# Block 1's depthwise 5x5 stage on the tensor engine: two channel sets per pass, with the matching PSUM evacuation and q reordering

A Trainium2 kernel in raw Bass, reviewed for correctness before it was run.

## The reference

~~~python
import numpy as np
import jax
import jax.numpy as jnp
def _softmax(x, axis=-1):
    return jax.nn.softmax(x, axis=axis)
def _gelu(x):
    return jax.nn.gelu(x, approximate=True)
def _silu(x):
    return jax.nn.silu(x)
def _sigmoid(x):
    return jax.nn.sigmoid(x)
def _layernorm(x, axis=-1, eps=1e-05):
    m = jnp.mean(x, axis=axis, keepdims=True)
    v = jnp.var(x, axis=axis, keepdims=True)
    return (x - m) / jnp.sqrt(v + eps)
def _scatter_add(tgt, idx, src, axis=0):
    return tgt.at[idx].add(src)
def _segment_sum(src, seg, n):
    return jax.ops.segment_sum(src, seg, n)
kernel_name = 'mk_conv_preact_d2_conv_nchw512_r4_0d3fc5'
def setup_inputs(seed: int=0):
    np.random.seed(seed)
    _w = jnp.asarray
    def _rec_inputs():
        import jax
        import jax.numpy as jnp
        _gk = jax.random.key(seed)
        x = -0.000125 + 0.9999 * jax.random.normal(jax.random.fold_in(_gk, 1), (16, 128, 16, 16), jnp.float32)
        return x
    x = _rec_inputs()
    def _L0_conv_setup():
        import jax, jax.numpy as jnp
        import numpy as np
        B, DIM, H, W = (16, 128, 16, 16)
        HEADS, DH = (8, 16)
        INNER = HEADS * DH
        EPS = 1e-05
        def chan_ln(x, g):
            mean = jnp.mean(x, axis=1, keepdims=True)
            var = jnp.var(x, axis=1, keepdims=True)
            return (x - mean) * jax.lax.rsqrt(var + EPS) * g[None, :, None, None]
        def depthwise3x3(x, w):
            return jax.lax.conv_general_dilated(x, w, window_strides=(1, 1), padding='SAME', feature_group_count=x.shape[1], dimension_numbers=('NCHW', 'OIHW', 'NCHW'))
        key = jax.random.key(seed)
        ks = jax.random.split(key, 8)
        def w(k, shape, scale=0.05):
            return jax.random.normal(k, shape, dtype=jnp.float32) * scale
        return {'fmap': jax.random.normal(ks[0], (B, DIM, H, W), dtype=jnp.float32), 'g_norm': jnp.ones((DIM,), jnp.float32), 'q_w1': w(ks[1], (INNER, DIM)), 'q_dw': w(ks[2], (INNER, 1, 3, 3)), 'k_w1': w(ks[3], (INNER, DIM)), 'k_dw': w(ks[4], (INNER, 1, 3, 3)), 'v_w1': w(ks[5], (INNER, DIM)), 'v_dw': w(ks[6], (INNER, 1, 3, 3)), 'out_w': w(ks[7], (DIM, INNER)), 'g_out': jnp.ones((DIM,), jnp.float32)}
    _L0_conv_all = _L0_conv_setup()
    _L0_conv_in = {k: v for k, v in _L0_conv_all.items() if k in ('g_norm', 'q_w1', 'q_dw', 'k_w1', 'k_dw', 'v_w1', 'v_dw', 'out_w', 'g_out')}
    del _L0_conv_all
    def _L1_conv_setup():
        import jax, jax.numpy as jnp
        from jax import lax
        import numpy as np
        DIM = 8
        BN_EPS = 1e-05
        ATT_EPS = 1e-15
        key = jax.random.key(seed)
        ks = jax.random.split(key, 6)
        B, C, H, W = (2, 128, 32, 32)
        total_dim = 128
        c3 = 3 * total_dim
        x = jax.random.normal(ks[0], (B, C, H, W), dtype=jnp.float32)
        w_qkv = jax.random.normal(ks[1], (c3, C), dtype=jnp.float32) * 0.02
        w_dw = jax.random.normal(ks[2], (c3, 1, 5, 5), dtype=jnp.float32) * 0.05
        w_pw = jax.random.normal(ks[3], (c3, 8, 1, 1), dtype=jnp.float32) * 0.1
        w_proj = jax.random.normal(ks[4], (128, 2 * total_dim), dtype=jnp.float32) * 0.02
        bn_gamma = jnp.ones((128,), jnp.float32)
        bn_beta = jnp.zeros((128,), jnp.float32)
        bn_mean = jnp.zeros((128,), jnp.float32)
        bn_var = jnp.ones((128,), jnp.float32)
        return {'x': x, 'w_qkv': w_qkv, 'w_dw': w_dw, 'w_pw': w_pw, 'w_proj': w_proj, 'bn_gamma': bn_gamma, 'bn_beta': bn_beta, 'bn_mean': bn_mean, 'bn_var': bn_var}
    _L1_conv_all = _L1_conv_setup()
    _L1_conv_in = {k: v for k, v in _L1_conv_all.items() if k in ('w_qkv', 'w_dw', 'w_pw', 'w_proj', 'bn_gamma', 'bn_beta', 'bn_mean', 'bn_var')}
    del _L1_conv_all
    return {'x': x, 'L0_conv_g_norm': _L0_conv_in['g_norm'], 'L0_conv_q_w1': _L0_conv_in['q_w1'], 'L0_conv_q_dw': _L0_conv_in['q_dw'], 'L0_conv_k_w1': _L0_conv_in['k_w1'], 'L0_conv_k_dw': _L0_conv_in['k_dw'], 'L0_conv_v_w1': _L0_conv_in['v_w1'], 'L0_conv_v_dw': _L0_conv_in['v_dw'], 'L0_conv_out_w': _L0_conv_in['out_w'], 'L0_conv_g_out': _L0_conv_in['g_out'], 'L1_conv_w_qkv': _L1_conv_in['w_qkv'], 'L1_conv_w_dw': _L1_conv_in['w_dw'], 'L1_conv_w_pw': _L1_conv_in['w_pw'], 'L1_conv_w_proj': _L1_conv_in['w_proj'], 'L1_conv_bn_gamma': _L1_conv_in['bn_gamma'], 'L1_conv_bn_beta': _L1_conv_in['bn_beta'], 'L1_conv_bn_mean': _L1_conv_in['bn_mean'], 'L1_conv_bn_var': _L1_conv_in['bn_var']}
def reference(x, L0_conv_g_norm, L0_conv_q_w1, L0_conv_q_dw, L0_conv_k_w1, L0_conv_k_dw, L0_conv_v_w1, L0_conv_v_dw, L0_conv_out_w, L0_conv_g_out, L1_conv_w_qkv, L1_conv_w_dw, L1_conv_w_pw, L1_conv_w_proj, L1_conv_bn_gamma, L1_conv_bn_beta, L1_conv_bn_mean, L1_conv_bn_var):
    import jax
    import jax.numpy as jnp
    def _L0_conv_ref(fmap, g_norm, q_w1, q_dw, k_w1, k_dw, v_w1, v_dw, out_w, g_out):
        import jax, jax.numpy as jnp
        import numpy as np
        B, DIM, H, W = (16, 128, 16, 16)
        HEADS, DH = (8, 16)
        INNER = HEADS * DH
        EPS = 1e-05
        def chan_ln(x, g):
            mean = jnp.mean(x, axis=1, keepdims=True)
            var = jnp.var(x, axis=1, keepdims=True)
            return (x - mean) * jax.lax.rsqrt(var + EPS) * g[None, :, None, None]
        def depthwise3x3(x, w):
            return jax.lax.conv_general_dilated(x, w, window_strides=(1, 1), padding='SAME', feature_group_count=x.shape[1], dimension_numbers=('NCHW', 'OIHW', 'NCHW'))
        scale = DH ** (-0.5)
        x = chan_ln(fmap, g_norm)
        def proj(w1, dw):
            t = jnp.einsum('bcxy,oc->boxy', x, w1)
            return depthwise3x3(t, dw)
        q, k, v = (proj(q_w1, q_dw), proj(k_w1, k_dw), proj(v_w1, v_dw))
        def split_heads(t):
            b = t.shape[0]
            t = t.reshape(b, HEADS, DH, H * W)
            return t.transpose(0, 1, 3, 2).reshape(b * HEADS, H * W, DH)
        q, k, v = map(split_heads, (q, k, v))
        q = jax.nn.softmax(q, axis=-1) * scale
        k = jax.nn.softmax(k, axis=-2)
        ctx = jnp.einsum('bnd,bne->bde', k, v)
        out = jnp.einsum('bnd,bde->bne', q, ctx)
        out = out.reshape(B, HEADS, H * W, DH).transpose(0, 1, 3, 2)
        out = out.reshape(B, INNER, H, W)
        out = jax.nn.silu(out)
        out = jnp.einsum('bcxy,oc->boxy', out, out_w)
        return chan_ln(out, g_out)
    def _L1_conv_ref(x, w_qkv, w_dw, w_pw, w_proj, bn_gamma, bn_beta, bn_mean, bn_var):
        import jax, jax.numpy as jnp
        from jax import lax
        import numpy as np
        DIM = 8
        BN_EPS = 1e-05
        ATT_EPS = 1e-15
        B, C, H, W = x.shape
        dn = ('NCHW', 'OIHW', 'NCHW')
        qkv = jnp.einsum('bchw,oc->bohw', x, w_qkv)
        y = lax.conv_general_dilated(qkv, w_dw, (1, 1), [(2, 2), (2, 2)], feature_group_count=w_dw.shape[0], dimension_numbers=dn)
        y = lax.conv_general_dilated(y, w_pw, (1, 1), [(0, 0), (0, 0)], feature_group_count=w_pw.shape[0] // w_pw.shape[1], dimension_numbers=dn)
        mqkv = jnp.concatenate([qkv, y], axis=1)
        N = H * W
        mqkv = mqkv.reshape(B, -1, 3 * DIM, N)
        q = jax.nn.relu(mqkv[:, :, :DIM])
        k = jax.nn.relu(mqkv[:, :, DIM:2 * DIM])
        v = mqkv[:, :, 2 * DIM:]
        v = jnp.pad(v, ((0, 0), (0, 0), (0, 1), (0, 0)), constant_values=1.0)
        vk = jnp.einsum('bhdn,bhen->bhde', v, k)
        out = jnp.einsum('bhde,bhen->bhdn', vk, q)
        out = out[:, :, :-1] / (out[:, :, -1:] + ATT_EPS)
        out = out.reshape(B, -1, H, W)
        out = jnp.einsum('bchw,oc->bohw', out, w_proj)
        inv = bn_gamma / jnp.sqrt(bn_var + BN_EPS)
        out = out * inv[None, :, None, None] + (bn_beta - bn_mean * inv)[None, :, None, None]
        return out
    def _gn(v, G=32, eps=1e-05):
        B_, C_, H_, W_ = v.shape
        g = v.reshape(B_, G, C_ // G, H_, W_)
        m = jnp.mean(g, axis=(2, 3, 4), keepdims=True)
        s = jnp.var(g, axis=(2, 3, 4), keepdims=True)
        return ((g - m) / jnp.sqrt(s + eps)).reshape(v.shape)
    def _ln_c(v, eps=1e-06):
        m = jnp.mean(v, axis=1, keepdims=True)
        s = jnp.var(v, axis=1, keepdims=True)
        return (v - m) / jnp.sqrt(s + eps)
    def _ln_t(v, eps=1e-05):
        m = jnp.mean(v, axis=-1, keepdims=True)
        s = jnp.var(v, axis=-1, keepdims=True)
        return (v - m) / jnp.sqrt(s + eps)
    def _to_tokens(v):
        B_, C_, H_, W_ = v.shape
        return v.reshape(B_, C_, H_ * W_).transpose(0, 2, 1)
    def _from_tokens(t, like):
        B_, C_, H_, W_ = like.shape
        return t.transpose(0, 2, 1).reshape(B_, C_, H_, W_)
    x = x + _L0_conv_ref(_gn(x), L0_conv_g_norm, L0_conv_q_w1, L0_conv_q_dw, L0_conv_k_w1, L0_conv_k_dw, L0_conv_v_w1, L0_conv_v_dw, L0_conv_out_w, L0_conv_g_out)
    x = x + _L1_conv_ref(_gn(x), L1_conv_w_qkv, L1_conv_w_dw, L1_conv_w_pw, L1_conv_w_proj, L1_conv_bn_gamma, L1_conv_bn_beta, L1_conv_bn_mean, L1_conv_bn_var)
    return x
_drawn_inputs = setup_inputs
def setup_inputs(seed=0):
    import zlib
    import numpy as np
    out = dict(_drawn_inputs(seed))
    spreads = {'L0_conv_g_norm': (1.0, 0.6),
     'L0_conv_g_out': (1.0, 0.6),
     'L1_conv_bn_gamma': (1.0, 0.6),
     'L1_conv_bn_beta': (0.0, 0.338),
     'L1_conv_bn_mean': (0.0, 0.1),
     'L1_conv_bn_var': (1.0, 0.6)}
    factors = {'L0_conv_q_w1': 8.0,
     'L0_conv_q_dw': 8.0,
     'L0_conv_k_w1': 8.0,
     'L0_conv_k_dw': 8.0,
     'L1_conv_w_qkv': 7.312,
     'L1_conv_w_dw': 8.0,
     'L1_conv_w_pw': 8.0,
     'L1_conv_w_proj': 7.686}
    for name, (base, spread) in spreads.items():
        noise = np.random.default_rng([zlib.crc32(name.encode()), seed]).standard_normal(out[name].shape)
        drawn = base * np.exp(spread * noise) if base else spread * noise
        out[name] = jnp.asarray(drawn.astype(out[name].dtype))
    for name, factor in factors.items():
        out[name] = (out[name] * factor).astype(out[name].dtype)
    return out
~~~

## The kernel before

This version passed the check below.

Parts that the change does not touch are left out, as marked.

~~~python
from contextlib import ExitStack
import concourse.bass as bass
from concourse import mybir
F32 = mybir.dt.float32
F32R = mybir.dt.float32r
I32 = mybir.dt.int32
ALU = mybir.AluOpType
ACT = mybir.ActivationFunctionType
AX = mybir.AxisListType
P = 128
C = 128
B, HH, WW = 16, 16, 16
NPOS = HH * WW
PAIRS = B // 2
PC = 2 * NPOS
XL, XH = 4, 4
CG = 8
NG = 3 * C // CG
GT = C // CG
NQ = 4
QC = C // NQ
NS = NG // 2
TS = GT // 2
HC = C // 2
UC = NS * CG
US = 256
CHUNK = 8
NC = NS // CHUNK
XQ = 4
QN = B * HH // XQ
GR = (0, 0), (0, 1), (1, 0), (1, 1)
VARIANT = 1, 0, 0, 2
# ... lines 33 to 36 left out
PITCH = 8
PAD = 16
FRONT1 = 11
X_BANKS = 0, 1, 3
SETS_AHEAD = 2
GN1 = ((0, 2, 8), (2, 5, 10), (5, 8, 13))
KV_AT = 320
TSLOTS = 4
EPS = 1e-5
ATT_EPS = 1e-15
RSQRT_MAGIC = 1595932665.0
N0, N1 = -0.703952253, 0.703952253 * 2.38924456
H0, H1, H2 = 0.375, -1.25, 1.875
def conv_blocks_kernel(nc, x, g_norm, q_w1, q_dw, k_w1, k_dw, v_w1, v_dw, out_w, g_out,
                       w_qkv, w_dw, w_pw, w_proj, bn_gamma, bn_beta, bn_mean, bn_var, out):
    ctx = ExitStack()
    with ctx:
        def sb(name, shape, dt=F32):
            return ctx.enter_context(nc.sbuf_tensor(name, shape, dt))
        def sem(name):
            return ctx.enter_context(nc.semaphore(name))
# ... lines 58 to 70 left out
        rows0 = nc.dram_tensor("tap_rows0", (CG, n0), F32).ap()
        rows1 = nc.dram_tensor("tap_rows1", (CG, n1), F32).ap()
# ... lines 73 to 113 left out
        with nc.sbuf_tensor("cin", [P, NC, XH, XQ, CHUNK, QN], F32) as cin:
# ... lines 115 to 120 left out
        banks = ctx.enter_context(nc.psum_tensor("bank", [P, 8, 512], F32))
# ... lines 122 to 212 left out
        def by_quarter(t):
            return t.rearrange("p (h e) -> p h e", h=NQ)
        def quad(n):
            return slice(QC * n, QC * (n + 1))
        def heads_q(n):
            return cpos[0][:, :, :, quad(n)].rearrange("p i x (h d) -> p (i x) h d", d=HD0)
        def over_heads(t, n):
            return t[:, n].unsqueeze(3).broadcast_to([P, PAIRS * XL, 2, HD0])
        def half(n):
            return slice(HC * n, HC * (n + 1))
        def kv_sums(n):
# ... lines 224 to 227 left out
        def blocks(t):
            return t.rearrange("p (x c) -> p x c", c=QC)
        def odd_quads(queue, g, r, to, q, done):
            frm = to - 1 if r == 0 else (to + 1) % XH
            queue.dma_start(cin[quad(2 * g + r), :, to, q], cin[quad(2 * g + 1 - r), :, frm, q]).then_inc(done, 16)
        def both_odd_quads(queue, g, r, c):
            to, frm = (cin[quad(2 * g + n), c, :, XQ - 1] for n in (r, 1 - r))
            queue.dma_start(to[:, 1:4:2], frm[:, 2::-2] if r else frm[:, 0:3:2]).then_inc(s_db[c], 16)
        @block.sync
        def _(sp):
# ... lines 238 to 244 left out
            def spread(rows, ks, done):
                size = NS * ks * PITCH
                for g in range(2):
                    for r in range(2):
                        for l in range(XL):
                            o = PAD + g * size + ks // 2 - 2 - l + 4 * (1 - r)
                            at = QC * (2 * g + r) + CG * l
                            sp.dma_start(taps[at:at + CG, 0:size], rows[:, o:o + size]).then_inc(done, 16)
            def odd_quads_of_block(b):
                for q in range(XQ - 1):
# ... lines 255 to 279 left out
        def _(pool):
# ... lines 281 to 325 left out
            def band(n, ks, weight):
                if n >= TSLOTS:
                    pool.wait_ge(s_grp, n - TSLOTS + 1)
                src = taps[:, 0:NS * ks * PITCH].rearrange("p (s k n) -> p s k n", s=NS, k=ks)[:, n % NS]
                dst = tband[:, n % TSLOTS, 0:ks * 3 * QC].rearrange("p (k v z) -> p k v z", k=ks, v=3)[:, :, 0]
# ... lines 331 to 356 left out
            def mask_v(i, ready, values=None):
# ... lines 358 to 361 left out
                last.then_inc(ready, 1)
            pool.wait_ge(s_ce, NS)
            for step in range(PAIRS + 4):
                if step < PAIRS:
# ... lines 366 to 370 left out
            for i in range(PAIRS):
                pool.wait_ge(s_vr, 2 * (i + 1))
                pool.wait_ge(s_cx, PAIRS) if i < 2 else pool.wait_ge(s_kv, i - 1)
                mask_v(i, s_v1, ring_b[:, i % 2, :])
                if i == 2:
# ... lines 376 to 379 left out
            for n in range(TSLOTS, NS):
                band1(n)
            pool.wait_ge(s_ce, 2 * NS)
            for i in range(1, PAIRS):
                pool.wait_ge(s_kv, PAIRS + i - 1)
                mask_v(i, s_v1)
        @block.scalar
        def _(act):
# ... lines 388 to 391 left out
            for t, w in enumerate((q_dw, k_dw, v_dw)):
                n = GT * K0 * K0
                act.dma_start(dwst0[:, t * n:(t + 1) * n].rearrange("c (g k) -> c g k", g=GT),
                              w.rearrange("(g c) a h w -> c g (a h w)", c=CG)).then_inc(s_dw, 16)
            act.dma_start(dwst1.rearrange("c (g k) -> c g k", g=NG),
                          w_dw.rearrange("(g c) a h w -> c g (a h w)", c=CG)).then_inc(s_dw, 16)
            act.dma_start(staging[:, 4 * C:7 * C].rearrange("p (t c) -> p t c", t=3),
                          w_qkv.rearrange("(t p) c -> p t c", t=3)).then_inc(s_w, 16)
# ... lines 400 to 408 left out
            a.mul(owt[:, :], bank[0][:, 3 * C:4 * C], 0.5).then_inc(s_wte, 1)
            def normed(n, src, dst):
                act.wait_ge(s_ln, n + 1)
                for xl in range(XL):
# ... lines 413 to 447 left out
            def edges(n, ks):
                act.wait_ge(s_tn, n + 1)
                dst = tband[:, n % TSLOTS, 0:ks * 3 * QC].rearrange("p (k v z) -> p k v z", k=ks, v=3)
                for e in range(2):
                    last = a.activation(dst[:, :, 1 + e], dst[:, :, 0], ACT.Copy, scale=row_edge[:, e:e + 1])
                last.then_inc(s_tb, 1)
            act.wait_ge(s_mask, 1)
            for n in range(TSLOTS):
# ... lines 456 to 462 left out
            for g in range(2):
                a.copy(pw[half(g), :, :].rearrange("p (t s) o -> p t s o", t=3),
                       bank[5][half(g), 0:3 * C].rearrange("p (s g t o) -> p g t s o", s=TS, g=2, t=3)[:, g])
            a.copy(wpt[:, :, :].rearrange("p t c -> p (t c)"), bank[6][:, 0:2 * C]).then_inc(s_wte, 1)
            def residual(i):
# ... lines 468 to 472 left out
            for n in range(NS):
                if n >= TSLOTS:
                    edges(n, K0)
                if 4 <= n < 4 + PAIRS:
# ... lines 477 to 499 left out
            def tanh(i):
                act.wait_ge(s_o, i + 1)
                if i >= 2:
                    act.wait_ge(s_pr, i - 1)
                a.activation(ring_d[:, i % 2, :], bank[4][:, :], ACT.Tanh, scale=0.5).then_inc(s_th, 1)
            def z_normed(i):
                if i >= 2:
                    act.wait_ge(s_zt, i - 1)
                normed(PAIRS + i, bank[5 + i % 2][:, :], ring_e[:, i % 2, :])
            def xg1(i):
                act.wait_ge(s_gn, 3 + [i < i1 for i0, i1, _ in GN1].index(True))
                act.wait_ge(s_kt, PAIRS) if i < 2 else act.wait_ge(s_qkv, 2 * (PAIRS + i - 1))
                if i >= 2:
                    act.wait_ge(s_qp, i - 1)
                for b in range(2):
                    n = 2 * i + b
                    last = a.activation(image(ring_a[:, i % 2, :], b), image(xres[:, i, :], b),
                                        ACT.Identity, scale=gn_s[:, n:n + 1], bias=gn_b[:, n:n + 1])
                last.then_inc(s_xg1, 1)
            def front1(i):
                act.wait_ge(s_cx, PAIRS) if i < 2 else act.wait_ge(s_kv, i - 1)
                act.wait_ge(s_o, PAIRS) if i < 2 else act.wait_ge(s_v1, i - 1)
                for n in range(2):
                    act.wait_ge(s_cin, 2 * (PAIRS + i) + n + 1)
                    at = slice(n * PC // 2, (n + 1) * PC // 2)
                    ps = unit(n)
                    a.activation(ring_c[:, i % 2, at].rearrange("p (l c) -> p l c", l=XL),
                                 ps[:, :, HC:2 * HC], ACT.Relu)
                    a.copy(ring_b[:, i % 2, at].rearrange("p (l c) -> p l c", l=XL),
                           ps[:, :, 2 * HC:3 * HC]).then_inc(s_vr, 1)
            def raw_q_out(i):
                act.wait_ge(s_qp, i + 1)
                act.wait_ge(s_pr, PAIRS) if i < 2 else act.wait_ge(s_num, i - 1)
                a.activation(ring_d[:, i % 2, :].rearrange("p (b n y) -> p b n y", b=2, y=HH),
                             bank[4][:, :].rearrange("p (n y b) -> p b n y", b=2, y=HH), ACT.Relu).then_inc(s_q1, 1)
            def q_out1(n):
                act.wait_ge(s_qt1, n + 1)
                act.wait_ge(s_num, PAIRS + n - 1)
                a.activation(ring_d[:, n % 2, :].rearrange("p (b n y) -> p b n y", b=2, y=HH),
                             bank[3][:, :].rearrange("p (n y b) -> p b n y", b=2, y=HH), ACT.Relu).then_inc(s_qc1, 1)
            def half_out(i):
                act.wait_ge(s_ot, i + 1)
                a.copy(half0[:, i, :], bank[7][:, :]).then_inc(s_half, 1)
            for step in range(FRONT1 + PAIRS + 4):
                if 0 <= step - 3 < PAIRS:
                    tanh(step - 3)
                if 0 <= step - 1 < PAIRS:
                    q_out(step - 1)
                if 0 <= step - 5 < PAIRS:
                    z_normed(step - 5)
                if 0 <= step - 1 < PAIRS:
                    k_out(step - 1)
                if step < PAIRS:
                    k_exp(step)
                n = step - FRONT1
                if 0 <= n + 1 < PAIRS:
                    xg1(n + 1)
                if 0 <= n - 4 < PAIRS:
                    half_out(n - 4)
                if 0 <= n < PAIRS:
                    front1(n)
                    raw_q_out(n)
                if n == PAIRS - 1:
                    last_odd_quads(1)
                if 0 <= n - 4 < TSLOTS:
                    edges(NS + n - 4, K1)
            def k_relu(i):
                if i == 0:
                    act.wait_ge(s_ce, NS + 2 * TS)
                k = cpos[1][:, i].rearrange("p x c -> p (x c)")
                a.activation(k, k, ACT.Relu).then_inc(s_k1, 1)
            for n in range(TSLOTS, NS):
                edges(NS + n, K1)
                if n >= 2 * TS + TSLOTS:
                    k_relu(n - 2 * TS - TSLOTS)
            for i in range(PAIRS - TSLOTS, PAIRS):
                k_relu(i)
            for i in range(PAIRS):
                last = a.activation(xres[:, i, :], xres[:, i, :], ACT.Identity, bias=bn_bias[:, :])
            last.then_inc(s_xb, 1)
            def half1_out(i):
# ... lines 581 to 583 left out
                a.copy(half1[:, i % 2, :], bank[7][:, :]).then_inc(s_half, 1)
            act.wait_ge(s_grp, 2 * NS)
            for step in range(PAIRS + 3):
                if 0 <= step - 2 < PAIRS:
# ... lines 588 to 591 left out
        def _(dve):
            v = nc.vector
            links = [0]
            def link(ins, meanwhile=None):
# ... lines 596 to 600 left out
                dve.wait_ge(s_chain, n)
            def rsqrt(dst, var, n, work=None):
                w, y, t = newt[:, 0, 0:n], newt[:, 1, 0:n], newt[:, 2, 0:n]
                link(v.tensor_scalar(w, var, EPS, None, ALU.add), work)
# ... lines 605 to 611 left out
                link(v.tensor_tensor(t, t, w, ALU.mult), work)
                link(v.scalar_tensor_tensor(out=dst, in0=t, scalar=N0 * H2, in1=y, op0=ALU.add, op1=ALU.mult), work)
            def tap_rows():
                dve.wait_ge(s_dw, 16 * 4)
                dve.wait_ge(s_zero, 1)
                rows = zrow0[:, PAD:PAD + NG * K0 * PITCH].rearrange("c (g s k n) -> c g s k n", g=2, s=NS, k=K0)
                src = dwst0.rearrange("c (s g k n) -> c g s k n", s=NS, g=2, k=K0)
                for g in range(2):
                    last = v.tensor_copy(rows[:, g, :, :, 0:K0], src[:, g, :, :, ::-1])
                last.then_inc(s_z0, 1)
                dve.wait_ge(s_zero, 2)
# ... lines 623 to 664 left out
            def gn_scale(c, b0, n, ps, work=None):
# ... lines 666 to 668 left out
                v.scalar_tensor_tensor(out=gn_b[:, b0:b0 + n], in0=gtmp[:, 0, 0:n], scalar=-1.0,
                                       in1=gn_s[:, b0:b0 + n], op0=ALU.mult, op1=ALU.mult).then_inc(s_gn, 1)
            def tile_stats(n, src, xl):
                if xl == 0:
                    if n >= 1:
                        dve.wait_ge(s_lmv, n)
                    dve.wait_ge(s_xgt, n + 1) if n < PAIRS else dve.wait_ge(s_pr, n - PAIRS + 1)
                return v.bn_stats(lstats[:, xl, :], tile(src, xl))
            def moments(n, src, work, begun=0):
                for xl in range(begun, XL):
                    last = tile_stats(n, src, xl)
                link(last, work)
                if n >= 2:
# ... lines 682 to 687 left out
            def conv_in(n, i, ps):
                o = i % 2 * QN // 2
                v.transpose(cin[:, :, 2 * n, i // 2, :, o:o + QN // 2],
                            ps[:, :, 0:UC].rearrange("p l (s c) -> p s l c", c=CG)).then_inc(s_cin, 1)
            def x_stats(b0, b1):
                for b in range(b0, b1):
                    if b % 4 == 0:
                        dve.wait_ge(s_x[b // 4], 16)
                    last = v.bn_stats(gstats[:, b, :], xin[:, b * NPOS:(b + 1) * NPOS])
                return last
            link(x_stats(0, B // 2))
            gn_aggregate(0, 0, B // 2)
            gn_variance(0, 0, B // 2, bank[7])
            gn_scale(0, 0, B // 2, bank[7])
            dve.wait_ge(s_gn, 1)
            v.tensor_scalar(image3(ring_a[:, 0, :], 1), natural(xin[:, NPOS:2 * NPOS]), gn_s[:, 1:2], gn_b[:, 1:2],
                            ALU.mult, ALU.add).then_inc(s_xg0, 1)
            tap_rows()
            for step in range(PAIRS + 3):
                work = []
                if 0 <= step - 3 < PAIRS:
                    def convert(n, i=step - 3):
                        dve.wait_ge(s_qkv, 2 * i + n + 1)
                        conv_in(n, i, unit(2 + n))
                    work = [lambda n=n: convert(n) for n in range(2)]
                if step < PAIRS:
                    moments(step, bank[X_BANKS[step % 3]][:, :], None)
                for left in work:
                    left()
                if step == 0:
                    link(x_stats(B // 2, B))
                    gn_aggregate(1, B // 2, B // 2)
                if step == 1:
                    gn_variance(1, B // 2, B // 2, bank[7])
                if step == 2:
                    gn_scale(1, B // 2, B // 2, bank[7])
                    dve.wait_ge(s_ident, 1)
                    small_masks()
                    fold_batchnorm()
            def conv_out(n):
                dve.wait_ge(s_grp, n + 1)
                for q in range(2):
                    g = 2 * (n % TS) + q
                    last = v.transpose(cpos[n % NS // TS][:, :, :, g * CG:(g + 1) * CG],
                                       bank[2 * (n % 4) + q][:, 0:B * HH])
                last.then_inc(s_ce, 1)
            def q_max(n):
                dve.wait_ge(s_ce, 2 * n + 2)
                v.tensor_reduce(qmax[:, n], heads_q(n), op=ALU.max, axis=AX.X).then_inc(s_qm, 1)
            def q_sum(n):
                dve.wait_ge(s_qe, n + 1)
                link(v.tensor_reduce(qsum[:, n], heads_q(n), op=ALU.add, axis=AX.X))
                v.reciprocal(qsum[:, n], qsum[:, n]).then_inc(s_qr, 1)
            def k_max(i):
                dve.wait_ge(s_kq, i + 1)
                v.tensor_reduce(kneg[:, 2 * i:2 * i + 2],
                                bank[0][:, :].rearrange("p (n y b) -> p b n y", b=2, y=HH),
                                op=ALU.max, axis=AX.XY, negate=True).then_inc(s_kn, 1)
            dve.wait_ge(s_r0, 16)
            dve.wait_ge(s_r1, 16)
            for n in range(NS):
                conv_out(n)
                if n % 2 == 1 and n // 2 < NQ:
                    q_max(n // 2)
                m = n - 9
                if m >= 0 and m % 2 == 0 and m // 2 < NQ:
                    q_sum(m // 2)
            k_max(0)
            def ctx_mask(i):
                dve.wait_ge(s_ke, i + 1)
                link(v.reciprocal(krec[:, 2 * i:2 * i + 2], ksum[:, 2 * i:2 * i + 2]))
                dve.wait_ge(s_cx, i + 1)
                if i >= 2:
                    dve.wait_ge(s_o, i - 1)
                for b in range(2):
                    last = v.scalar_tensor_tensor(
                        out=by_quarter(ctxm[:, i % 2, b, 0:C]), in0=over_quarters(bank[3][:, b * QC:(b + 1) * QC]),
                        scalar=krec[:, 2 * i + b:2 * i + b + 1], in1=by_quarter(mask16[:, :]),
                        op0=ALU.mult, op1=ALU.mult)
                last.then_inc(s_cm, 1)
            def silu(i):
                dve.wait_ge(s_th, i + 1)
                v.scalar_tensor_tensor(out=ring_d[:, i % 2, :], in0=ring_d[:, i % 2, :], scalar=1.0,
                                       in1=bank[4][:, :], op0=ALU.add, op1=ALU.mult).then_inc(s_sl, 1)
            def x1(i):
                dve.wait_ge(s_zt, i + 1)
                dve.wait_ge(s_xp, i + 1)
# ... lines 775 to 784 left out
            def kv_mask(n):
                dve.wait_ge(s_kv, n + 1)
                dve.wait_ge(s_o, PAIRS) if n < 2 else dve.wait_ge(s_num, n - 1)
                kv, size = kv_sums(n), [P, 2, NQ, QC]
                v.tensor_tensor(ctxm[:, n % 2, :, 0:C].rearrange("p b (h e) -> p b h e", h=NQ),
                                kv[:, :, 0:QC].unsqueeze(2).broadcast_to(size),
                                by_quarter(mask8[:, :]).unsqueeze(1).broadcast_to(size), ALU.mult)
                v.tensor_tensor(ctxm[:, n % 2, :, C:C + NH1],
                                mask8[:, :].rearrange("p (h d) -> p h d", d=HD1)[:, :, 0].unsqueeze(1).broadcast_to([P, 2, NH1]),
                                kv[:, :, QC:QC + 1].broadcast_to([P, 2, NH1]), ALU.mult).then_inc(s_kvm, 1)
            def attn_div(n):
                dve.wait_ge(s_num, n + 1)
                dve.wait_ge(s_zt, PAIRS) if n < 2 else dve.wait_ge(s_ot, n - 1)
                s = n % 2
                tiles = [bank[5 + b][:, 0:2 * (C + NH1)].rearrange("p (j c) -> p j c", j=2) for b in range(2)]
# ... lines 800 to 809 left out
            for step in range(FRONT1 + PAIRS + 1):
                work = []
                n = step - FRONT1
                if 0 <= step - 6 < PAIRS:
                    work.append(lambda: x1(step - 6))
                begun = 0
                for c, (i0, i1, at) in enumerate(GN1[:2]):
# ... lines 817 to 853 left out
            for n in range(NS, 2 * NS):
                conv_out(n)
            dve.wait_ge(s_ce, 2 * NS)
            dve.wait_ge(s_kv, PAIRS - 1)
            for b in range(2):
# ... lines 859 to 878 left out
        def _(pe):
            t_ = nc.tensor
            def transposes(dst, src):
                for xl in range(XL):
                    last = t_.transpose(tile(dst, xl), src(xl), ident[:, :])
                return last
            def product(dst, stationary, moving, start=True, stop=True):
                return t_.matmul(dst, stationary, moving, start=start, stop=stop, skip_group_check=True)
            def gn_mean(c, k, b0, n, ps):
                pe.wait_ge(s_gnv, 2 * c + k + 1)
                product(ps[:, B * k:B * k + n], mean4[:, :], gmv[:, b0:b0 + n, k]).then_inc(s_gnp, 1)
            def units(n, rows, w, n0):
                for l in range(XL):
                    for g in range(2):
                        for r in range(2):
                            x = (XL * (2 * n + r) - 2 + l) % WW
                            at = x % XL * P + x // XL * QC
                            o = l % 2 * US
                            last = product(bank[n0 + 2 * n + l // 2][quad(2 * g + r), o:o + UC], rows[:, at:at + QC],
                                           w[:, :].rearrange("p (s g c) -> p g s c", g=2, c=CG)[:, g])
                return last
            pe.wait_ge(s_const, 1)
# ... lines 901 to 923 left out
                    i = step
                    pe.wait_ge(s_xg, i + 1)
                    if i == 0:
                        pe.wait_ge(s_xg0, 1)
                    if i >= 3:
                        pe.wait_ge(s_nrm, i - 2)
                    transposes(bank[X_BANKS[i % 3]], lambda xl: tile(ring_a[:, i % 2, :], xl)).then_inc(s_xgt, 1)
                if step - 3 in (0, PAIRS - 2):
                    front_units(step - 3)
                if 0 <= step - 2 < PAIRS:
                    back(step - 2)
                if 0 <= step - 3 < PAIRS and step - 3 not in (0, PAIRS - 2):
                    front_units(step - 3)
                if step == 1:
                    gn_mean(1, 0, B // 2, B // 2, bank[7])
                if step == 2:
                    gn_mean(1, 1, B // 2, B // 2, bank[7])
            pe.wait_ge(s_nrm, PAIRS)
            pe.wait_ge(s_bnw, 1)
            pe.wait_ge(s_w, 16 * 8)
            pe.wait_ge(s_cin, 2 * PAIRS)
            for n in range(3):
                t_.transpose(tile(bank[4], n), wst[4 + n], ident[:, :])
            for n in range(3):
                product(tile(bank[5], n), pwrep[:, n].rearrange("p x c -> p (x c)"), ident[:, :])
            for n in range(2):
                last = t_.transpose(tile(bank[6], n), wst[9 - n], ident[:, :])
            last.then_inc(s_wt, 1)
            def conv(n, ks):
                s, band = n % NS, tband[:, n % TSLOTS, :]
                order = [ks // 2] + [k for k in range(ks) if k != ks // 2]
                pe.wait_ge(s_tb, n + 1)
                if s >= 4:
                    pe.wait_ge(s_ce, n - 3)
                if n == 0:
                    pe.wait_ge(s_da, (XQ - 1) * 16 * 8)
                if n == NS:
                    pe.wait_ge(s_da, 2 * (XQ - 1) * 16 * 8)
                if s % CHUNK == 0:
                    pe.wait_ge(s_db[s // CHUNK], (n // NS + 1) * 16 * 4)
                for k in order:
                    dy = k - ks // 2
                    lo, hi = max(0, -dy), min(HH, HH - dy)
                    for j in (0, 2, 1, 3):
                        o = (3 * k + VARIANT[j]) * QC
                        for g in range(2):
                            dst = bank[2 * (n % 4) + g][quad(j), 0:B * HH].rearrange("p (q i n) -> p q i n", q=XQ, i=2)
                            src = cin[half(g), s // CHUNK, j, :, s % CHUNK].rearrange("p q (i n) -> p q i n", i=2)
                            last = product(dst[:, :, :, 2 * lo:2 * hi], band[half(g), o:o + QC],
                                           src[:, :, :, 2 * (lo + dy):2 * (hi + dy)],
                                           start=k == order[0], stop=k == order[-1])
                last.then_inc(s_grp, 1)
            def kq_transpose(i):
                if i == 0:
                    pe.wait_ge(s_ce, NS - 3)
                    pe.wait_ge(s_qn, NQ)
                else:
                    pe.wait_ge(s_ke, i)
                    pe.wait_ge(s_qc, i)
                transposes(bank[0], lambda xl: cpos[1][:, i, xl])
                transposes(bank[1], lambda xl: cpos[0][:, i, xl]).then_inc(s_kq, 1)
            for n in range(NS):
                if n == 2:
                    pe.wait_ge(s_wte, 2)
                conv(n, K0)
            kq_transpose(0)
            def k_back(i):
                pe.wait_ge(s_ke, i + 1)
                if i == 0:
                    pe.wait_ge(s_ce, NS)
                if i >= 1:
                    pe.wait_ge(s_kp, i)
                transposes(bank[2], lambda xl: tile(ring_a[:, i % 2, :], xl)).then_inc(s_kt, 1)
            def context(i):
                pe.wait_ge(s_kp, i + 1)
                pe.wait_ge(s_vm, i + 1)
                if i >= 1:
                    pe.wait_ge(s_cm, i)
                for xl in range(XL):
                    for h in range(NQ):
                        last = product(bank[3][quad(h), 0:2 * QC], tile(ring_c[:, i % 2, :], xl)[:, quad(h)],
                                       ring_v[:, i % 2, :, xl * NQ + h, 0:QC], start=xl == 0, stop=xl == XL - 1)
                last.then_inc(s_cx, 1)
            def attend(i):
                pe.wait_ge(s_cm, i + 1)
                pe.wait_ge(s_qc, i + 1)
                if i >= 1:
                    pe.wait_ge(s_sl, i)
                for b in range(2):
                    last = product(image(bank[4][:, :], b), ctxm[:, i % 2, b, 0:C], image(ring_b[:, i % 2, :], b))
                last.then_inc(s_o, 1)
            def project(i):
# ... lines 1016 to 1018 left out
                for xl in range(XL):
                    last = product(tile(bank[5 + i % 2], xl), tile(ring_d[:, i % 2, :], xl), owt[:, :])
                last.then_inc(s_pr, 1)
            def z_transpose(i):
# ... lines 1023 to 1037 left out
            def raw_q(i):
                pe.wait_ge(s_q1, i) if i else pe.wait_ge(s_gn, 4)
                product(bank[4][:, :], w1q[:, :], ring_a[:, i % 2, :]).then_inc(s_qp, 1)
            def q_transpose1(i):
                if i == 0:
                    pe.wait_ge(s_ce, 2 * NS - 2)
                else:
                    pe.wait_ge(s_qc1, i)
                transposes(bank[3], lambda xl: cpos[0][:, i, xl]).then_inc(s_qt1, 1)
            def kv_product(n):
                if n < PAIRS:
                    pe.wait_ge(s_vr, 2 * (n + 1))
                else:
                    pe.wait_ge(s_k1, n - PAIRS + 1)
                if n == PAIRS:
                    pe.wait_ge(s_vfirst, 1)
                else:
                    pe.wait_ge(s_v1, n + 1 if n < PAIRS else n)
                if n == 0:
                    pe.wait_ge(s_nrm, 2 * PAIRS)
                else:
                    pe.wait_ge(s_kvm, n)
                if 1 <= n < PAIRS:
                    pe.wait_ge(s_div, n)
                if n == PAIRS:
                    pe.wait_ge(s_ce, 2 * NS)
                for x in range(2 * XL if n < PAIRS else XL):
                    for q in range(NQ):
                        if n < PAIRS:
                            rows, cols = half(q // 2), slice(x * HC + q % 2 * QC, x * HC + q % 2 * QC + QC)
                            k, values = ring_c[rows, n % 2, cols], ring_v[rows, n % 2, :, 2 * x + q % 2, :]
                        else:
                            k, values = cpos[1][:, n - PAIRS, x, quad(q)], ring_v[:, n % 2, :, x * NQ + q, :]
                        to = kv_sums(n).rearrange("p b c -> p (b c)")[quad(q)]
                        last = product(to, k, values, start=x == 0,
                                       stop=x == (2 * XL if n < PAIRS else XL) - 1)
                last.then_inc(s_kv, 1)
            def attend1(n):
                pe.wait_ge(s_kvm, n + 1)
                pe.wait_ge(s_q1, n + 1) if n < PAIRS else pe.wait_ge(s_qc1, n - PAIRS + 1)
                if n == 0:
                    pe.wait_ge(s_nrm, 2 * PAIRS)
                else:
                    pe.wait_ge(s_div, n)
                for b in range(2):
                    for j in range(2):
                        last = product(bank[5 + b][:, j * (C + NH1):(j + 1) * (C + NH1)],
                                       tile(ring_d[:, n % 2, :], 2 * b + j), ctxm[:, n % 2, b, :])
                last.then_inc(s_num, 1)
            def o_transpose(n):
                pe.wait_ge(s_div, n + 1)
                if n == 0:
                    pe.wait_ge(s_gn, 5)
                else:
                    pe.wait_ge(s_half, n)
                transposes(bank[7], lambda xl: tile(ring_e[:, n % 2, :], xl)).then_inc(s_ot, 1)
# ... lines 1094 to 1097 left out
                gn_mean(2 + c, k, 2 * i0, 2 * (i1 - i0), gn_sums[c])
            for step in range(FRONT1 + PAIRS + 2):
                n = step - FRONT1
                if 0 <= step - 6 < PAIRS:
                    z_transpose(step - 6)
                if step == GN1[1][2] + 1:
                    gn_of_block1(1, 0)
                if 0 <= step - 4 < PAIRS:
                    project(step - 4)
                if step == GN1[1][2] + 1:
                    gn_of_block1(1, 1)
                if 0 <= step - 3 < PAIRS:
                    attend(step - 3)
                if 0 <= step - 2 < PAIRS:
                    context(step - 2)
                if 0 <= step - 1 < PAIRS:
                    k_back(step - 1)
                if 1 <= step < PAIRS:
                    kq_transpose(step)
                if step == GN1[0][2]:
                    gn_of_block1(0, 0)
                if step == GN1[0][2] + 1:
                    gn_of_block1(0, 1)
                if 0 <= n < PAIRS:
                    qkv1(n)
                if step == GN1[2][2] + 1:
                    gn_of_block1(2, 1)
                if 0 <= n - 1 < PAIRS:
                    kv_product(n - 1)
                if 0 <= n < PAIRS:
                    raw_q(n)
                if step == GN1[2][2]:
                    gn_of_block1(2, 0)
                if PAIRS <= n < PAIRS + SETS_AHEAD:
                    if n == PAIRS:
                        pe.wait_ge(s_vr, 2 * PAIRS)
                    conv(NS + n - PAIRS, K1)
                if n == 3:
                    attend1(n - 1)
                if 0 <= n - 3 < PAIRS:
                    o_transpose(n - 3)
                if 0 <= n - 1 < PAIRS and n != 3:
                    attend1(n - 1)
            o_transpose(PAIRS - 1)
            pe.wait_ge(s_half, PAIRS)
            for n in range(SETS_AHEAD, NS):
                conv(NS + n, K1)
            def final(i, half):
                if half == 1:
                    pe.wait_ge(s_half, PAIRS + i + 1)
                elif i >= 1:
                    pe.wait_ge(s_y, 2 * i)
                last = product(bank[2][:, :], wpt[:, half, :], half1[:, i % 2, :] if half else half0[:, i, :],
                               start=half == 0, stop=half == 1)
                if half == 1:
                    last.then_inc(s_fin, 1)
            for step in range(PAIRS + 3):
                if 0 <= step - 3 < PAIRS:
                    if step > 3:
                        final(step - 3, 0)
                    final(step - 3, 1)
                if 0 <= step - 2 < PAIRS:
                    o_transpose(PAIRS + step - 2)
                if step < PAIRS:
                    q_transpose1(step)
                if step == 0:
                    final(0, 0)
                if 0 <= step - 1 < PAIRS:
                    attend1(PAIRS + step - 1)
                if step < PAIRS:
                    kv_product(PAIRS + step)
_INS = ["x", "L0_conv_g_norm", "L0_conv_q_w1", "L0_conv_q_dw", "L0_conv_k_w1", "L0_conv_k_dw", "L0_conv_v_w1",
        "L0_conv_v_dw", "L0_conv_out_w", "L0_conv_g_out", "L1_conv_w_qkv", "L1_conv_w_dw", "L1_conv_w_pw",
        "L1_conv_w_proj", "L1_conv_bn_gamma", "L1_conv_bn_beta", "L1_conv_bn_mean", "L1_conv_bn_var"]
def kernel(**inputs):
    import numpy as _np
    import concourse.bacc as _bacc
    from concourse import mybir as _mybir
    from concourse.bass_utils import run_bass_kernel_spmd as _run
    nc = _bacc.Bacc("TRN2", target_bir_lowering=False, num_devices=1)
    arrays, args = {}, []
    for name in _INS:
        a = _np.ascontiguousarray(inputs[name])
        arrays[f"in_{name}_dram"] = a
        args.append(nc.dram_tensor(f"in_{name}_dram", a.shape, _mybir.dt.from_np(a.dtype), kind="ExternalInput").ap())
    shape = inputs["x"].shape
    args.append(nc.dram_tensor("out_dram", shape, _mybir.dt.float32, kind="ExternalOutput").ap())
# ... lines 1185 to 1188 left out
~~~

## The change

The 5x5 convolution of block 1 used one matmul per row quarter, each with a 256-column moving operand. The new `conv_two_sets` handles two channel sets together. Quarters 1 and 2 share the unmodified band, so they run as one 512-column matmul, and the two edge quarters lie side by side in one PSUM quadrant, so that each bank is filled completely. `conv_out` then evacuates each of a set's two banks in two half-height transposes, which leaves the quarters in the order 0, 1, 3, 2 on the partitions of `cpos`. `q_out1` swaps the last two back when it writes `ring_d`.

~~~diff
--- before.py
+++ after.py
@@ -534,10 +534,14 @@
                              bank[4][:, :].rearrange("p (n y b) -> p b n y", b=2, y=HH), ACT.Relu).then_inc(s_q1, 1)
             def q_out1(n):
                 act.wait_ge(s_qt1, n + 1)
                 act.wait_ge(s_num, PAIRS + n - 1)
-                a.activation(ring_d[:, n % 2, :].rearrange("p (b n y) -> p b n y", b=2, y=HH),
-                             bank[3][:, :].rearrange("p (n y b) -> p b n y", b=2, y=HH), ACT.Relu).then_inc(s_qc1, 1)
+                to = ring_d[:, n % 2, :].rearrange("p (b l h y) -> p b l h y", b=2, l=XL, h=XH)
+                frm = bank[3][:, :].rearrange("p (l h y b) -> p b l h y", l=XL, h=XH, b=2)
+                for b in range(2):
+                    a.activation(to[:, b, :, 0:2], frm[:, b, :, 0:2], ACT.Relu)
+                    last = a.activation(to[:, b, :, 2:4], frm[:, b, :, 3:1:-1], ACT.Relu)
+                last.then_inc(s_qc1, 1)
             def half_out(i):
                 act.wait_ge(s_ot, i + 1)
                 a.copy(half0[:, i, :], bank[7][:, :]).then_inc(s_half, 1)
             for step in range(FRONT1 + PAIRS + 4):
@@ -725,12 +729,17 @@
                     small_masks()
                     fold_batchnorm()
             def conv_out(n):
                 dve.wait_ge(s_grp, n + 1)
-                for q in range(2):
+                for q in range(2 if n < NS else 0):
                     g = 2 * (n % TS) + q
                     last = v.transpose(cpos[n % NS // TS][:, :, :, g * CG:(g + 1) * CG],
                                        bank[2 * (n % 4) + q][:, 0:B * HH])
+                for q in range(2 if n >= NS else 0):
+                    g = 2 * (n % TS) + q
+                    for x in range(2):
+                        last = v.transpose(cpos[n % NS // TS][half(x), :, :, g * CG:(g + 1) * CG],
+                                           bank[2 * (n // 2 % 4) + q][half(n % 2), x * B * HH:(x + 1) * B * HH])
                 last.then_inc(s_ce, 1)
             def q_max(n):
                 dve.wait_ge(s_ce, 2 * n + 2)
                 v.tensor_reduce(qmax[:, n], heads_q(n), op=ALU.max, axis=AX.X).then_inc(s_qm, 1)
@@ -956,10 +965,8 @@
                 if s >= 4:
                     pe.wait_ge(s_ce, n - 3)
                 if n == 0:
                     pe.wait_ge(s_da, (XQ - 1) * 16 * 8)
-                if n == NS:
-                    pe.wait_ge(s_da, 2 * (XQ - 1) * 16 * 8)
                 if s % CHUNK == 0:
                     pe.wait_ge(s_db[s // CHUNK], (n // NS + 1) * 16 * 4)
                 for k in order:
                     dy = k - ks // 2
@@ -972,8 +979,34 @@
                             last = product(dst[:, :, :, 2 * lo:2 * hi], band[half(g), o:o + QC],
                                            src[:, :, :, 2 * (lo + dy):2 * (hi + dy)],
                                            start=k == order[0], stop=k == order[-1])
                 last.then_inc(s_grp, 1)
+            def conv_two_sets(m):
+                order = [K1 // 2] + [k for k in range(K1) if k != K1 // 2]
+                pe.wait_ge(s_tb, NS + 2 * m + 2)
+                if m >= 4:
+                    pe.wait_ge(s_ce, NS + 2 * (m - 3))
+                if m == 0:
+                    pe.wait_ge(s_da, 2 * (XQ - 1) * 16 * 8)
+                c = 2 * m // CHUNK
+                if 2 * m % CHUNK == 0:
+                    pe.wait_ge(s_db[c], 2 * 16 * 4)
+                for k in order:
+                    dy = k - K1 // 2
+                    lo, hi = max(0, -dy), min(HH, HH - dy)
+                    for variant, x0, x1 in ((0, 1, 3), (1, 0, 1), (2, 3, 4)):
+                        at = (3 * k + variant) * QC
+                        for h in range(2):
+                            s = 2 * m + h
+                            for g in range(2):
+                                o = B * HH * (variant == 2)
+                                dst = bank[2 * (m % 4) + g][quad(2 * h + (variant == 0)), o:o + (x1 - x0) * B * HH]
+                                src = cin[half(g), c, x0:x1, :, s % CHUNK].rearrange("p x q (i n) -> p (x q) i n", i=2)
+                                last = product(dst.rearrange("p (x i n) -> p x i n", i=2, n=QN // 2)[:, :, :, 2 * lo:2 * hi],
+                                               tband[half(g), s % TSLOTS, at:at + QC],
+                                               src[:, :, :, 2 * (lo + dy):2 * (hi + dy)],
+                                               start=k == order[0], stop=k == order[-1])
+                last.then_inc(s_grp, 2)
             def kq_transpose(i):
                 if i == 0:
                     pe.wait_ge(s_ce, NS - 3)
                     pe.wait_ge(s_qn, NQ)
@@ -1130,19 +1163,19 @@
                     gn_of_block1(2, 0)
                 if PAIRS <= n < PAIRS + SETS_AHEAD:
                     if n == PAIRS:
                         pe.wait_ge(s_vr, 2 * PAIRS)
-                    conv(NS + n - PAIRS, K1)
+                    conv_two_sets(n - PAIRS)
                 if n == 3:
                     attend1(n - 1)
                 if 0 <= n - 3 < PAIRS:
                     o_transpose(n - 3)
                 if 0 <= n - 1 < PAIRS and n != 3:
                     attend1(n - 1)
             o_transpose(PAIRS - 1)
             pe.wait_ge(s_half, PAIRS)
-            for n in range(SETS_AHEAD, NS):
-                conv(NS + n, K1)
+            for m in range(SETS_AHEAD, TS):
+                conv_two_sets(m)
             def final(i, half):
                 if half == 1:
                     pe.wait_ge(s_half, PAIRS + i + 1)
                 elif i >= 1:
~~~

## The check

The check is the build for the chip, then a run in the instruction-level simulator with its race detector on. The run must end, and the outputs must be finite and agree with the reference within bounds. The ways it can end:

A. it passes
B. a data race: two accesses to the same memory (SBUF, PSUM or DRAM) that nothing orders, a PSUM bank conflict among them
C. a semaphore race: a wait that different increments can meet, or an increment or clear that is not ordered with a wait and can change what the wait sees
D. deadlock or hang: instructions wait on each other for ever, whether the build finds the cycle, the simulator stops, or the run times out
E. NaN or inf turns up in an output or on the way
F. wrong values: finite, but they differ from the reference by more than the check allows
G. a read of memory that was never written or still holds another tile's data, or an access out of bounds
H. the build refuses the kernel: no space, an operand or instruction that the hardware rules do not allow, or a check of the builder such as low-precision accumulation
I. the chip stops the program with an error

## The review, before the run

**Trip counts (least trust).** The constants give `NG = 3*128//8 = 48`, `GT = 16`, `NS = 24` and `TS = GT // 2 = 8`. `TS` is the number of sets per tensor, as `cpos[n % NS // TS]` confirms. Block 1 therefore has 24 sets, or 12 pairs.

The step loop issues `conv_two_sets(0)` and `conv_two_sets(1)`. The tail is `for m in range(SETS_AHEAD, TS)`, so m runs from 2 to 7. That makes 8 pairs, or 16 sets. Sets 16 to 23, the whole v third, are never convolved. The bound needed is `NS // 2`.

Counting `s_grp`: block 0 adds 24 and block 1 adds 8 × 2 = 16, so it stops at 40. The waits then stand as follows.
- DVE: `for n in range(NS, 2 * NS): conv_out(n)` passes n = 39, which brings `s_ce` to 40. `conv_out(40)` waits for `s_grp` ≥ 41 for ever.
- PE: the final loop begins with `q_transpose1(0)`, which waits for `s_ce` ≥ 2*NS-2 = 46. It sees 40.
- Pool: `band` for n = 44 waits for `s_grp` ≥ 41.
- ACT: `edges(44)` waits for the band that Pool cannot build. Later, `act.wait_ge(s_grp, 2 * NS)` wants 48.

No other matmul shown increments `s_grp`, so nothing releases these waits.

**PSUM written bits (a second fault, behind the first).** In quad `2*h`, variant 1 owns columns 0:256 and variant 2 owns 256:512 of the same bank. Both use `start=k == order[0]`. The Trainium skill's page "PSUM — Partial Sum Buffer" says that a first matmul clears the bits of the whole 2 KiB bank in the quadrants it writes.

At k = 2, variant 2's start therefore clears the bits variant 1 has just set. The next variant-1 matmul (k = 0, rows y 2..15) overwrites instead of adding. Row y = 1 is overwritten at k = 1 and row y = 0 at k = 3. Quarter 0 loses its centre tap in every row. This would give finite wrong values, but the outputs are compared only if the run ends.

**Bank reuse: safe.** Pair m uses banks `2*(m%4)` and the next one. For m ≥ 4 it waits for `s_ce` ≥ NS+2(m-3), which covers both sets of pair m-4. Pairs 0 and 1 now fill all 512 columns of banks 0..3, and `s_vr` ≥ 16 shows that the front reads are finished. Banks 4..7 are free after `s_half` ≥ 8 and the `s_div` and `s_q1` waits before it. `kv_sums` is not fully shown.

**Band slots: safe.** Pair m waits for `s_tb` ≥ NS+2m+2. Slots are `s % 4`, so two pairs fit. `band(NS+4)` needs `s_grp` ≥ 25, and pair 0 brings it to 26. The first four edges are issued inside ACT's step loop, so pairs 0 and 1 can start.

**Input readiness: safe.** The `s_da` wait moved to m = 0. `s_db` is awaited at m = 0 and 4 with the same totals as before.

**Evacuation: safe.** `n//2 % 4` equals `m % 4` because 12 % 4 = 0, and `half(n % 2)` matches h. The partition order becomes quarters 0, 1, 3, 2.

**Order downstream: safe.** The k and v contractions do not depend on order, since both come from `cpos` with the same partitions. Batch is innermost, so the batch masks still hold. `frm[:, b, :, 3:1:-1]` reads 3 then 2, which restores natural order.

**Shapes: safe.** In `cin`, x and q merge (strides 2048 and 512). The moving operand has at most 512 columns, and the two row halves write different banks.

**Build risk: small.** `then_inc(s_grp, 2)` is an unusual compute increment, and the half transposes may start input and output at different partitions.

Chances: A 1%, B 2%, C 1%, D 88%, E 0%, F 3%, G 1%, H 4%, I 0%.

Forecast: D.

## The result

The version deadlocked.

~~~text
DeadlockException: Deadlock detected!
simulate(): machine quiescent with 45 timeline(s) still parked — deadlock:
  core 0 I-1392: parked on SemWait { wait: SyncWait { sync_type: semaphore, id: 136, ant_name: Some("inner_band_ready"), wait_mode: sem_ge_imm, wait_value: Some(45), wait_reg: None }, receive_overhead_ns: 8 }
  core 0 I-1393: parked on DeviceAcquire { device: Engine { engine: Activation, component: WAIT_STAGE }, role: OTHER, parts: DeviceParts { mask: 65535, mode: 0 } }
  core 0 I-1395: parked on DeviceAcquire { device: Engine { engine: Activation, component: WAIT_STAGE }, role: OTHER, parts: DeviceParts { mask: 65535, mode: 0 } }
  core 0 I-1397: parked on DeviceAcquire { device: Engine { engine: Activation, component: WAIT_STAGE }, role: OTHER, parts: DeviceParts { mask: 65535, mode: 0 } }
  core 0 I-1398: parked on DeviceAcquire { device: Engine { engine: Activation, component: WAIT_STAGE }, role: OTHER, parts: DeviceParts { mask: 65535, mode: 0 } }
  core 0 I-1399: parked on DeviceAcquire { device: Engine { engine: Activation, component: WAIT_STAGE }, role: OTHER, parts: DeviceParts { mask: 65535, mode: 0 } }
  core 0 I-1401: parked on DeviceAcquire { device: Engine { engine: Activation, component: WAIT_STAGE }, role: OTHER, parts: DeviceParts { mask: 65535, mode: 0 } }
  core 0 I-1402: parked on DeviceAcquire { device: Engine { engine: Activation, component: WAIT_STAGE }, role: OTHER, parts: DeviceParts { mask: 65535, mode: 0 } }
  core 0 I-1403: parked on DeviceAcquire { device: Engine { engine: Activation, component: WAIT_STAGE }, role: OTHER, parts: DeviceParts { mask: 65535, mode: 0 } }
  core 0 I-1408: parked on DeviceAcquire { device: Engine { engine: Activation, component: ISSUE_QUEUE }, role: OTHER, parts: DeviceParts { mask: 65535, mode: 0 } }
  core 0 I-172: parked on SemWait { wait: SyncWait { sync_type: semaphore, id: 181, ant_name: Some("y_natural"), wait_mode: sem_ge_imm, wait_value: Some(1), wait_reg: None }, receive_overhead_ns: 0 }
  core 0 I-2481: parked on SemWait { wait: SyncWait { sync_type: semaphore, id: 142, ant_name: Some("conv_sets_done"), wait_mode: sem_ge_imm, wait_value: Some(41), wait_reg: None }, receive_overhead_ns: 7 }
  core 0 I-2482: parked on DeviceAcquire { device: Engine { engine: DVE, component: WAIT_STAGE }, role: OTHER, parts: DeviceParts { mask: 65535, mode: 0 } }
  core 0 I-2483: parked on DeviceAcquire { device: Engine { engine: DVE, component: WAIT_STAGE }, role: OTHER, parts: DeviceParts { mask: 65535, 
~~~

## The repair

A later version passed the same check. Against the failing version:

~~~diff
--- before.py
+++ after.py
@@ -998,20 +998,21 @@
                         for h in range(2):
                             s = 2 * m + h
                             for g in range(2):
                                 o = B * HH * (variant == 2)
                                 dst = bank[2 * (m % 4) + g][quad(2 * h + (variant == 0)), o:o + (x1 - x0) * B * HH]
                                 src = cin[half(g), c, x0:x1, :, s % CHUNK].rearrange("p x q (i n) -> p (x q) i n", i=2)
                                 last = product(dst.rearrange("p (x i n) -> p x i n", i=2, n=QN // 2)[:, :, :, 2 * lo:2 * hi],
                                                tband[half(g), s % TSLOTS, at:at + QC],
                                                src[:, :, :, 2 * (lo + dy):2 * (hi + dy)],
-                                               start=k == order[0], stop=k == order[-1])
-                last.then_inc(s_grp, 2)
+                                               start=k == order[0] and variant != 2, stop=k == order[-1])
+                            if k == order[-1] and variant == 2:
+                                last.then_inc(s_grp, 1)
             def kq_transpose(i):
                 if i == 0:
                     pe.wait_ge(s_ce, NS - 3)
                     pe.wait_ge(s_qn, NQ)
                 else:
                     pe.wait_ge(s_ke, i)
                     pe.wait_ge(s_qc, i)
                 transposes(bank[0], lambda xl: cpos[1][:, i, xl])
                 transposes(bank[1], lambda xl: cpos[0][:, i, xl]).then_inc(s_kq, 1)
@@ -1167,19 +1168,19 @@
                     conv_two_sets(n - PAIRS)
                 if n == 3:
                     attend1(n - 1)
                 if 0 <= n - 3 < PAIRS:
                     o_transpose(n - 3)
                 if 0 <= n - 1 < PAIRS and n != 3:
                     attend1(n - 1)
             o_transpose(PAIRS - 1)
             pe.wait_ge(s_half, PAIRS)
-            for m in range(SETS_AHEAD, TS):
+            for m in range(SETS_AHEAD, NS // 2):
                 conv_two_sets(m)
             def final(i, half):
                 if half == 1:
                     pe.wait_ge(s_half, PAIRS + i + 1)
                 elif i >= 1:
                     pe.wait_ge(s_y, 2 * i)
                 last = product(bank[2][:, :], wpt[:, half, :], half1[:, i % 2, :] if half else half0[:, i, :],
                                start=half == 0, stop=half == 1)
                 if half == 1:
~~~

## Which parts matter

Each of these was run through the same check:

- only the part of the repair at lines 1007 to 1008 (from `start=k == order[0], stop=k == order[-1])`) of the failing version: deadlocked, as before
- only the part of the repair at lines 1176 to 1176 (from `for m in range(SETS_AHEAD, TS):`) of the failing version: gave wrong values ("output 0 (16, 128, 16, 16): relative error 1.401e-01 (under 2e-2 is asked for); farthest at (1, 124, 10, 3): -6.394957542419434 for 7.7137298583984375")

## Why

**Cause.** The constants give `NS = NG // 2` = 24 sets and `TS = GT // 2` = 8. Each call of `conv_two_sets` covers two sets, so block 1 needs 12 calls. The step loop makes the calls for m = 0 and 1. The tail, `for m in range(SETS_AHEAD, TS):`, makes those for m = 2 to 7. That is 8 calls and 16 sets. Sets 16 to 23, the v third, are never convolved.

**Code order and counts.** Block 0 adds 24 to `s_grp`. The 8 calls add 2 each through `last.then_inc(s_grp, 2)`, so it stops at 40.
- **Tensor engine:** the tail loop comes before the final step loop. That loop's first work at step 0 is `q_transpose1(0)`, which waits for `s_ce` ≥ 2*24 - 2 = 46.
- **DVE:** `for n in range(NS, 2 * NS): conv_out(n)` passes n = 24 to 39 and brings `s_ce` to 40. `conv_out(40)` then waits for `s_grp` ≥ 41.

The DVE therefore waits for an increment that the tensor engine's program does not contain. The tensor engine stands past its last convolution and waits for the DVE. This is a missing producer rather than two waits in the wrong order.

**The message.** "conv_sets_done" with `wait_value: Some(41)` fits `conv_out(40)`, and the next entries are parked on the DVE's wait stage. Pool's band 44 would wait for the same value, 44 - 4 + 1. "inner_band_ready" with 45 fits ACT's `edges(44)`, whose wait is `act.wait_ge(s_tn, n + 1)`.

**Repair.** The line `for m in range(SETS_AHEAD, NS // 2):` makes 12 calls, so `s_grp` reaches 48. Run alone, it ended the deadlock and gave wrong values (relative error 1.401e-01). The other part, run alone, deadlocked as before. The loop bound therefore cures the deadlock, and the other part has nothing to do with it.

**The second fault.** The wrong values come from a fault behind the first. In `quad(2 * h)` of each bank, variant 1 owns columns 0:256 and variant 2 owns 256:512, and both set `start` at k = 2. The Trainium skill's "PSUM — Partial Sum Buffer" says that such a start clears the written bits of the whole 2 KiB bank in that quadrant.

Variant 2's start therefore clears the bits variant 1 has just set. The next variant-1 matmuls overwrite the centre tap: rows 2 to 15 at k = 0, row 1 at k = 1, row 0 at k = 3. With `and variant != 2`, only variant 1 clears in that quadrant. Variant 2's first matmul finds its bits clear and overwrites, and later ones add. This is a cure and not a way to silence the check.

**The increment change.** The same part also replaces one increment of 2 by an increment of 1 after each set. By reading, this only releases the first set earlier: the total is the same, and the single increment already followed all matmuls of both sets. It was not run apart from the `start` change.

**Not settled.** The tool's list is cut off, so the tensor engine's and Pool's stops are inferred from the code. The code that waits on "y_natural" is not identified by the lines shown. That the `start` flag and not the increment mended the values rests on reading and the skill page. The loop bound together with the `start` change only is not run.

## On a chip

It would hang on the chip too, because the code holds no increment that could take `s_grp` past 40, and the skill page "Debugging Trainium Hangs" lists unsatisfiable semaphore waits among the causes of hangs. With the loop bound mended alone, the second `start` would give wrong numbers with no error, by what "PSUM — Partial Sum Buffer" reports as measured on trn2.

## The review in hindsight

The review was right. The deciding step was to turn the loop bounds into numbers: "That makes 8 pairs, or 16 sets", and then "it stops at 40". From there it followed the total to a stopped wait on each of four engines and named `conv_out(40)` with 41, which matches the "conv_sets_done" entry. It also named `edges(44)`, whose wait for 45 matches "inner_band_ready".

It found the second fault as well, the two starts in one bank and quadrant, and ranked it behind the first because "the outputs are compared only if the run ends". The run with only the loop bound mended bears that order out: it ended, with wrong values.

The places it called safe, among them the half-height transposes, the swap in `q_out1` and the bank reuse, were left unchanged by the repair, and the repaired version passed. Its small doubts about the build, the increment of 2 and the half transposes, did not come true: the failing version was built and ran until it deadlocked.

## What to carry to other kernels

When a change makes each trip do the work of two, recompute every bound of the loop and compare the total of increments with the largest wait on that semaphore. A constant that looks like half the old bound may count something else; here `TS` counts the sets of one tensor and `NS // 2` the pairs.
When two accumulation groups are open at once in one PSUM bank and quadrant, a second `start` clears the first group's written bits: check that no matmul after the first one issued there carries `start` while both are open, and that the groups' columns are disjoint. A deadlock can hide such a fault, so keep reading past the first failure.
